# A change to a kernel

A Trainium2 kernel in raw Bass. Each change is traced through the code before it is run; then its result is given, and at the end why.

## The inputs

From the reference program:

~~~python
kernel_name = 'mk_adaln_d2_jaxref_r8_3f3a02'
~~~

The reference program's inputs, by name, type and shape:

~~~text
L0_attn_x: float32 [16, 256, 128]
L0_attn_Wq: float32 [128, 128]
L0_attn_bq: float32 [128]
L0_attn_Wk: float32 [128, 128]
L0_attn_bk: float32 [128]
L0_attn_Wv: float32 [128, 128]
L0_attn_bv: float32 [128]
L0_attn_Wo: float32 [128, 128]
L0_attn_bo: float32 [128]
L0_attn_dp_w1: float32 [128, 64]
L0_attn_dp_b1: float32 [64]
L0_attn_ln_g: float32 [64]
L0_attn_ln_b: float32 [64]
L0_attn_dp_w2: float32 [64, 1]
L0_attn_dp_b2: float32 [1]
L0_attn_g_w1: float32 [1, 16]
L0_attn_g_b1: float32 [16]
L0_attn_g_w2: float32 [16, 1]
L0_attn_g_b2: float32 [1]
L0_ffn_Wq: float32 [128, 128]
L0_ffn_bq: float32 [128]
L0_ffn_Wk: float32 [128, 128]
L0_ffn_bk: float32 [128]
L0_ffn_Wv: float32 [128, 128]
L0_ffn_bv: float32 [128]
L0_ffn_Wo: float32 [128, 128]
L0_ffn_bo: float32 [128]
L0_ffn_Wg: float32 [128, 8]
L0_ffn_bg: float32 [8]
L0_ffn_W1: float32 [8, 128, 512]
L0_ffn_b1: float32 [8, 512]
L0_ffn_W2: float32 [8, 512, 128]
L0_ffn_b2: float32 [8, 128]
L0_c: float32 [16, 128]
L0_wmod: float32 [128, 768]
L1_attn_qkv_w: float32 [384, 128]
L1_attn_qkv_b: float32 [384]
L1_attn_kn_g: float32 [8]
L1_attn_kn_b: float32 [8]
L1_attn_vn_g: float32 [8]
L1_attn_vn_b: float32 [8]
L1_attn_temperature: float32 [16, 1, 1]
L1_attn_attn_bias: float32 [16, 8, 8]
L1_attn_p1_w: float32 [128, 128]
L1_attn_p1_b: float32 [128]
L1_attn_p2_w: float32 [128, 128]
L1_attn_p2_b: float32 [128]
L1_ffn_w_router: float32 [128, 8]
L1_ffn_w1: float32 [8, 128, 512]
L1_ffn_w2: float32 [8, 512, 128]
L1_ffn_bias: float32 [1, 1, 128]
L1_c: float32 [16, 128]
L1_wmod: float32 [128, 768]
~~~

## The kernel

This version passes the check below. Parts that the changes do not touch are left out, as marked.

~~~python
from contextlib import ExitStack
import numpy as np
import concourse.bass as bass
from concourse import mybir
F32 = mybir.dt.float32
F32R = mybir.dt.float32r
BF16 = mybir.dt.bfloat16
I32 = mybir.dt.int32
ALU = mybir.AluOpType
ACT = mybir.ActivationFunctionType
X_AXIS = mybir.AxisListType.X
B, S, C = 16, 256, 128
P = 128
QUAD = P // 4
TOK = B * S
NT = TOK // P
TPB = S // P
HEADS, HD = 16, 8
HID = 64
GW = 16
NE, FF = 8, 512
FC = FF // P
CHUNK = 512
NCH = TOK // CHUNK
CT = CHUNK // P
TOPK = 2
CAP = TOPK * TOK // NE
SLOTS = NE * CAP
EPS = 1e-5
MASKED = -1e30
ROW = C + 2
MOD = 6
class Step:
    def __init__(self, engine, emit, after):
        self.engine, self.emit, self.after, self.signals, self.value = engine, emit, after, False, None
class Landed:
    def __init__(self, stream, value):
        self.stream, self.value = stream, value
class Stream:
    def __init__(self, sem):
        self.sem, self.count = sem, 0
class Queues:
    def __init__(self, nc, new_sem):
        self.nc = nc
        self.lists = {n: [] for n in ("tensor", "vector", "scalar", "gpsimd", "sync")}
        self.sems = {n: new_sem(f"done_{n}") for n in ("tensor", "vector", "scalar", "gpsimd")}
    def step(self, engine, emit, after=()):
        s = Step(engine, emit, list(after))
        for a in s.after:
            if isinstance(a, Step):
                a.signals = True
        self.lists[engine].append(s)
        return s
    def dma(self, engine, stream, emit, after=()):
        s = self.step(engine, emit, after)
        s.stream = stream
        stream.count += 16
        return Landed(stream, stream.count)
    def number(self):
        for name, steps in self.lists.items():
            n = 0
            for s in steps:
                if s.signals:
                    n += 1
                    s.value = n
    def play(self, name, eng):
        seen = {}
        for s in self.lists[name]:
# ... lines 69 to 81 left out
            if hasattr(s, "stream"):
                inst.then_inc(s.stream.sem, 16)
            elif s.signals:
                inst.then_inc(self.sems[name], 1)
class Ring:
    def __init__(self, ids):
        self.free = [(i, []) for i in ids]
    def take(self):
        return self.free.pop(0)
    def leave(self, i, steps):
        self.free.append((i, list(steps)))
    def lend(self, i):
        at = next(n for n, f in enumerate(self.free) if f[0] == i)
        return self.free.pop(at)[1]
def room(ring, n):
    while len(ring.free) < n:
        yield
class Lanes:
    def __init__(self, tasks, width):
        self.tasks, self.width, self.active = list(tasks), width, []
    def advance(self):
        while self.tasks and len(self.active) < self.width:
            self.active.append(self.tasks.pop(0))
        for t in list(self.active):
            try:
                next(t)
            except StopIteration:
                self.active.remove(t)
        return bool(self.tasks or self.active)
def interleave(tasks, width):
    lanes = Lanes(tasks, width)
    while lanes.advance():
        pass
def build(nc, a, out):
    ctx = ExitStack()
    with ctx:
        def sb(name, shape, dt=F32):
            return ctx.enter_context(nc.sbuf_tensor(name, shape, dt))
        def new_sem(name):
            return ctx.enter_context(nc.semaphore(name))
        q = Queues(nc, new_sem)
        def pe(emit, after=()):
            return q.step("tensor", emit, after)
        def dve(emit, after=()):
            return q.step("vector", emit, after)
        def act(emit, after=()):
            return q.step("scalar", emit, after)
        def pool(emit, after=()):
            return q.step("gpsimd", emit, after)
        def mm(o, l, r, start=True, stop=True, after=(), skip=False):
            return pe(lambda e: e.matmul(o, l, r, start=start, stop=stop, skip_group_check=skip), after)
        def stream(name):
            return Stream(new_sem(name))
        def load(st, dst, src, after=(), engine="sync"):
            return q.dma(engine, st, lambda e: e.dma_start(dst, src), after)
        x = sb("x", [P, NT, C])
        hT = sb("hT", [P, TOK])
        hT3 = hT[:, :].rearrange("p (t c) -> p t c", c=C)
        big1 = sb("big1", [P, NT * (C + HID)])
        VAW = HEADS * (HD + 1) + P // 4 - (HD + 1)
# ... lines 142 to 145 left out
        ew2 = sb("ew2", [P, NE, FC, C])
        QR = 4
# ... lines 148 to 150 left out
        ident = sb("ident", [P, P])
# ... lines 152 to 154 left out
        before = sb("before", [P, P], BF16)
        ones_b = sb("ones_b", [P, P], BF16)
        psum = ctx.enter_context(nc.psum_tensor("psum", [P, 8, CHUNK], F32))
        def bank(i, n=CHUNK):
            return psum[:, i, 0:n]
        psum_ring = Ring(range(8))
        tmp_ring = Ring(range(8))
        def T(k):
            if k < 8:
                return tmp[:, k, :]
            at = TOK + 5 * C + (k - 8) * CHUNK
            return big1[:, at:at + CHUNK]
        q_parts = nc.dram_tensor("q_parts", [P, 3, TOK], F32, kind="Internal").ap()
        k_parts = nc.dram_tensor("k_parts", [P, 3, TOK], F32, kind="Internal").ap()
        routed = nc.dram_tensor("routed", [SLOTS, ROW], F32, kind="Internal").ap()
        answers = nc.dram_tensor("answers", [TOPK * TOK, C], F32, kind="Internal").ap()
        s_col, s_w, s_late, s_rowp, s_ew = (stream(n) for n in ("cols", "weights", "late", "rows", "experts"))
# ... lines 172 to 185 left out
        XT = NT // len(s_x)
        x_in = []
        def load_x(i):
            x_in.append(load(s_x[i], x[:, XT * i:XT * (i + 1), :], xd[:, XT * i:XT * (i + 1), :]))
        load_x(0)
        COLS = {}
# ... lines 192 to 200 left out
        for name, at in COLS.items():
# ... lines 202 to 212 left out
        def col(name, i=0):
            return cols[:, COLS[name] + i:COLS[name] + i + 1]
        ROWS = {}
# ... lines 216 to 224 left out
        for name, (at, n) in ROWS.items():
# ... lines 226 to 231 left out
        def row(name):
            at, n = ROWS[name]
            return rows[:, at:at + n]
# ... lines 235 to 240 left out
        def select(t, pattern, mult, base, fill, cmp, after):
            return pool(lambda e: e.affine_select(out=t, in_=t, pattern=pattern, compare_op=cmp, fill=fill,
                                                  base=base, channel_multiplier=mult), after)
# ... lines 244 to 264 left out
        s_fill = stream("fill")
        PARTS = 4
# ... lines 267 to 294 left out
        mod_in[1] = load(s_mod[1], wmod, a["L1_wmod"], [wmod_read])
        def spread_gates(l, gb_free):
            for n in range(B // 4):
                i, free = psum_ring.take()
                for k in range(4):
                    b = 4 * n + k
                    t, tfree = tmp_ring.take()
                    rep = dve(lambda e, t=t, b=b: e.tensor_copy(
                        T(t)[:, 0:P], modT[:, l, 5, b:b + 1].to_broadcast([P, P])), mod_ready[l] + tfree)
                    last = mm(psum[:, i, k * C:(k + 1) * C], T(t)[:, 0:P], ident[:, :],
                              after=[rep, identity] + free)
                    tmp_ring.leave(t, [last])
                cp = act(lambda e, i=i, n=n: e.copy(
                    gb_tok[:, 4 * n:4 * n + 4, :].rearrange("p b c -> p (b c)"), bank(i)), [last] + gb_free)
                psum_ring.leave(i, [cp])
            return cp
# ... lines 311 to 313 left out
        LG = 8
# ... lines 315 to 329 left out
        rstd_ready = {}
        def statistics(kind, g, x_ready):
            t0 = LG * g
            while any(t // TPB not in x_ready for t in range(t0, t0 + LG)):
                yield
            for t in range(t0, t0 + LG):
                st = dve(lambda e, t=t: e.bn_stats(stats[:, t, :], x[:, t, :]), [x_ready[t // TPB]])
                if t % 2:
                    yield
            for t in range(t0, t0 + LG):
                ag = dve(lambda e, t=t: e.bn_aggr(mv[:, t, :], stats[:, t, :]), [st])
            yield
            v = mv[:, t0:t0 + LG, 1]
            ev = dve(lambda e: e.tensor_scalar(v, v, EPS, None, ALU.add), [ag])
            rstd_ready[kind, g] = yield from rsqrt(rstd[:, t0:t0 + LG], v, ln_tmp[:, t0:t0 + LG], [ev])
        def with_statistics(kind, tasks, x_ready):
            per = LG // TPB
            out = [statistics(kind, 0, x_ready)]
            for b in range(B):
                if b % per == 0 and b // per + 1 < B // per:
                    out.append(statistics(kind, b // per + 1, x_ready))
                out.append(tasks(b))
            return out
        def normalise(b, kind):
            l, second = kind
            t0 = TPB * b
            while (kind, t0 // LG) not in rstd_ready:
                yield
            rs = rstd_ready[kind, t0 // LG]
            yield from room(tmp_ring, 1)
            i, free = psum_ring.take()
            k, tfree = tmp_ring.take()
            for n in range(TPB):
                t = t0 + n
                z = T(k)[:, n * C:(n + 1) * C]
                zs = dve(lambda e, z=z, t=t: e.tensor_scalar(z, x[:, t, :], mv[:, t, 0:1], rstd[:, t:t + 1],
                                                             ALU.subtract, ALU.mult), [rs] + tfree)
                tr = pe(lambda e, z=z, n=n, i=i: e.transpose(psum[:, i, n * P:(n + 1) * P], z, ident[:, :]),
                        [zs, identity] + free)
            tmp_ring.leave(k, [tr])
            g = 3 * second
            w = act(lambda e: e.activation(hT[:, b * S:(b + 1) * S], psum[:, i, 0:S], ACT.Identity,
                                           bias=modT[:, l, g, b:b + 1], scale=modT[:, l, g + 1, b:b + 1]),
                    [tr] + mod_ready[l])
            psum_ring.leave(i, [w])
            return w
        hready = {}
        VW = C + HID
# ... lines 378 to 432 left out
        GT = CHUNK // HID
        gated = {}
# ... lines 435 to 457 left out
            def rep(name, w=HID):
                return row(name).unsqueeze(1).to_broadcast([P, GT, w])
# ... lines 460 to 496 left out
        order = tasks[:1]
# ... lines 498 to 511 left out
        stacked, stack_free = {}, [[] for _ in range(QR)]
        mrow_ready = {}
        q_src = q_parts.rearrange("(i r) a t -> a r i t", i=4)
        k_src = k_parts.rearrange("(i r) a t -> a r i t", i=4)
        def stack(b):
            r = b % QR
            ts = slice(b * S, (b + 1) * S)
            n = b * S // CHUNK
            free = [part3_filled] + stack_free[r]
            for p in range(PARTS - 1):
                dq = load(s_qs[r], q_stack[r][p:P:PARTS, :, :].bitcast(F32), q_src[p, :, :, ts],
                          qk_stored[(n, 0)] + free)
                dk = load(s_ks[r], k_stack[r][p:P:PARTS, :, :].bitcast(F32), k_src[p, :, :, ts],
                          qk_stored[(n, 1)] + free)
            if b >= QR:
                dq = load(s_qs[r], q_stack[r][PARTS - 1:P:QUAD, :, :].bitcast(F32),
                          zeros[0:4, :].unsqueeze(1).to_broadcast([4, 4, S]), free)
            stacked[b] = [dq, dk]
        pair = Ring([])
        for i in range(3):
            pair.leave(i, psum_ring.lend(2 * i) + psum_ring.lend(2 * i + 1))
        o_free = psum_ring.lend(6) + psum_ring.lend(7)
        p_ring = Ring([])
        for i in range(4):
            p_ring.leave(i, tmp_ring.lend(2 * i) + tmp_ring.lend(2 * i + 1))
        for i in range(4, 8):
            p_ring.leave(i, [gated[NT - 1]])
        def pair_of_tiles(i):
            if i < 4:
                return tmp[:, 2 * i:2 * i + 2, :]
            at = 2 * CHUNK * (i - 4)
            return big1[:, at:at + 2 * CHUNK].rearrange("p (j n) -> p j n", j=2)
        maxes = sb("maxes", [P, 2, TPB, 4, 4])
        m_hi = sb("m_hi", [HEADS, 2, S], F32R)
        max_in = {}
        def max_unit(b, u):
            r = b % QR
            s, free = pair.take()
            qb, jp = (0, u) if u < 2 else (1, (u - 2) % 2)
            width = P * (qb + 1)
# ... lines 552 to 568 left out
            max_in.setdefault(b, []).append(red)
        def max_rows(b):
            r = b % QR
            s, free = pair.take()
            for qb in range(TPB):
                src = maxes[:, b % 2, qb, :, :].rearrange("p i j -> p (i j)")
                tr = pe(lambda e, src=src, qb=qb: e.transpose(
                    psum[0:HEADS, 2 * s, qb * P:(qb + 1) * P], src, ident[:, :]), [max_in[b][-1]] + free)
            wait = mrow_ready.get(b - 2, [])
            cp = dve(lambda e: e.tensor_copy(m_hi[:, b % 2, :], psum[0:HEADS, 2 * s, 0:S]), [tr] + wait)
            pair.leave(s, [cp])
            for i in range(4):
                d = load(s_m[r], q_stack[r][3:P:32, i, :].bitcast(F32), m_hi[4 * i:4 * i + 4, b % 2, :].bitcast(F32),
                         [cp])
            mrow_ready[b] = [d]
        def exp_unit(b, u):
            r = b % QR
            s, free = pair.take()
            kb, jp = (0, u % 2) if u < 4 else (1, u - 4)
            width = P * (2 - kb)
            ii = range(2 * (u // 2), 2 * (u // 2) + 2) if kb == 0 else range(4)
            for jl in range(2):
                out_m = bank(2 * s + jl).rearrange("p (g k) -> p g k", k=width)[:, :, 0:P]
                mm(out_m, ident_b[:, :], mask_kq[:, 0:len(ii), :], start=True, stop=False,
                   after=free + mrow_ready[b], skip=True)
            for n, i in enumerate(ii):
                for jl in range(2):
                    j = 2 * jp + jl
                    rows_ = slice(32 * j, 32 * j + 32)
                    last = mm(psum[:, 2 * s + jl, n * width:(n + 1) * width],
                              k_stack[r][rows_, i, kb * P:(kb + 1) * P], q_stack[r][rows_, i, kb * P:S],
                              start=False, stop=True, skip=True)
            pi, pfree = p_ring.take()
            dst = pair_of_tiles(pi)
            ex = act(lambda e: e.activation(dst, psum[:, 2 * s:2 * s + 2, :], ACT.Exp, scale=float(HD) ** -0.5),
                     [last] + pfree)
            pair.leave(s, [ex])
            return (b, u, kb, jp, list(ii), width, pi, ex, last)
        def value_unit(unit):
            nonlocal o_free
            b, u, kb, jp, ii, width, pi, ex, _ = unit
            weights = pair_of_tiles(pi)
            for n, i in enumerate(ii):
                for jl in range(2):
                    c = 2 * jp + jl
                    at = (4 * i + c) * (HD + 1)
                    last = mm(psum[QUAD * c:QUAD * (c + 1), 6 + i // 2, (i % 2) * S + kb * P:(i % 2 + 1) * S],
                              va_flat[:, TPB * b + kb, at:at + QUAD], weights[:, jl, n * width:(n + 1) * width],
                              start=kb == 0 and i % 2 == 0, stop=True,
                              after=[ex, gated[TPB * b + kb], va_pad] + (o_free if u == 0 else []), skip=True)
            p_ring.leave(pi, [last])
            if u == 5:
                k, free = p_ring.take()
                cp = act(lambda e: e.copy(pair_of_tiles(k), psum[:, 6:8, :]), [last] + free)
                o_free = [cp]
                turn[b] = (k, cp)
            return last
        turn = {}
        def turn_batch(b):
            k, cp = turn.pop(b)
            s, free = pair.take()
            for i in range(4):
                for qb in range(TPB):
                    at = (i % 2) * S + qb * P
                    tr = pe(lambda e, i=i, qb=qb, at=at: e.transpose(
                        psum[:, 2 * s + qb, i * P:(i + 1) * P], pair_of_tiles(k)[:, i // 2, at:at + P], ident[:, :]),
                        [cp] + free)
            p_ring.leave(k, [tr])
            o = psum[:, 2 * s:2 * s + 2, :].rearrange("p t (h d) -> p t h d", d=QUAD)
            rc = dve(lambda e: e.reciprocal(recip[:, b % 2, :, :], o[:, :, :, HD]), [tr])
            dst = hT3[:, TPB * b:TPB * (b + 1), :].rearrange("p t (h d) -> p t h d", d=HD)
            for qb in range(TPB):
                nm = dve(lambda e, qb=qb: e.tensor_tensor(
                    dst[:, qb, :, :], o[:, qb, :, 0:HD],
                    recip[:, b % 2, qb, :].unsqueeze(2).to_broadcast([P, HEADS, HD]), ALU.mult), [rc])
            pair.leave(s, [nm])
            attn_out[b] = nm
        recip = sb("recip", [P, 2, TPB, HEADS])
        attn_out = {}
        LEAD = 9
        for b in range(min(QR, B)):
            stack(b)
        m_next = 0
        def advance_max():
            nonlocal m_next
            if m_next < 6 * B:
                max_unit(m_next // 6, m_next % 6)
                m_next += 1
# ... lines 657 to 660 left out
        e1 = pool(lambda e: e.memset(empty_row[:, :], 0.0))
        e2 = pool(lambda e: e.memset(empty_row[:, C:C + 1], float(TOPK * TOK)), [e1])
        answers_z = answers.rearrange("(n p) c -> p n c", p=P)
        routed_z = routed.rearrange("(n p) c -> p n c", p=P)
        PIECE = SLOTS // P // 4
        background = [(s_ew, ew1[:, 0:4, :], a["L0_ffn_W1"][0:4].rearrange("e p f -> p e f")),
                      (s_ew, ew1[:, 4:8, :], a["L0_ffn_W1"][4:8].rearrange("e p f -> p e f")),
                      (s_ew, ew2[:, 0:4, :, :], a["L0_ffn_W2"][0:4].rearrange("e (k p) c -> p e k c", p=P)),
                      (s_ew, ew2[:, 4:8, :, :], a["L0_ffn_W2"][4:8].rearrange("e (k p) c -> p e k c", p=P))]
        for n in range(4):
            ns = slice(n * PIECE, (n + 1) * PIECE)
            background.append((s_fill, answers_z[:, ns, :], zeros[:, 0:C].unsqueeze(1).to_broadcast([P, PIECE, C])))
            background.append((s_fill, routed_z[:, ns, :], empty_row[:, :].unsqueeze(1).to_broadcast([P, PIECE, ROW])))
        landed = {}
        for _ in range(LEAD):
            advance_max()
        max_rows(0)
        rows_done = 1
        DELAY = 2
        waiting = []
        for e in range(6 * B):
            b, u = divmod(e, 6)
            advance_max()
            if u == 3 and background:
                st, dst, src = background.pop(0)
                landed[st] = load(st, dst, src, [e2])
            if rows_done < B and (m_next >= 6 * (rows_done + 1) + 1 or m_next == 6 * B):
                max_rows(rows_done)
                rows_done += 1
            for done in list(turn):
                turn_batch(done)
            if len(waiting) == DELAY:
                unit = waiting.pop(0)
                lv = value_unit(unit)
            waiting.append(exp_unit(b, u))
            if u == 5 and b + QR < B:
                stack_free[b % QR] = [waiting[-1][-1]]
                stack(b + QR)
        for unit in waiting:
            va_read = value_unit(unit)
        turn_batch(B - 1)
        ew_in = landed[s_ew]
        answers_zero = routed_empty = fills_in = landed[s_fill]
        for i in range(3):
            free = pair.lend(i)
            for k in (2 * i, 2 * i + 1):
                psum_ring.leave(k, free)
        for k in (6, 7):
            psum_ring.leave(k, o_free)
        for i in range(4):
            free = p_ring.lend(i)
            for k in (2 * i, 2 * i + 1):
                tmp_ring.leave(k, free)
        w_raw = big1[:, TOK:TOK + 5 * C].rearrange("p (g c) -> p g c", c=C)
        s_raw = stream("weights1")
        load(s_raw, w_raw[:, 0:3, :], a["L1_attn_qkv_w"].rearrange("(g p) c -> p g c", p=P), [va_read])
        load(s_raw, w_raw[:, 3, :], a["L1_attn_p1_w"])
        w_raw_in = load(s_raw, w_raw[:, 4, :], a["L1_attn_p2_w"])
        for k in range(8, 10):
            tmp_ring.leave(k, [va_read])
        LANES = 5
        small = sb("small", [P, 2, MOD, B])
        def gated_bias(l, g, name, slot):
            return dve(lambda e: e.tensor_scalar(small[:, l, slot, :], modT[:, l, g, :], col(name), None, ALU.mult),
                       mod_ready[l] + [cols_in])
        bo_ready = gated_bias(0, 2, "L0_attn_bo", 0)
        def add_back(n, src_tmp, ready):
            i, free = psum_ring.take()
            for k in range(CT):
                tr = pe(lambda e, k=k, i=i: e.transpose(psum[:, i, k * P:(k + 1) * P],
                                                       src_tmp[:, k * P:(k + 1) * P], ident[:, :]), ready + free)
            xs = x[:, CT * n:CT * (n + 1), :]
            ad = dve(lambda e, i=i: e.tensor_tensor(xs, xs, bank(i).rearrange("p (t c) -> p t c", c=C), ALU.add),
                     [tr])
            psum_ring.leave(i, [ad])
            return tr, ad
        x1 = {}
        for n in range(NCH):
            i, free = psum_ring.take()
            for k in range(CT):
                t = CT * n + k
                tr = pe(lambda e, k=k, t=t, i=i: e.transpose(psum[:, i, k * P:(k + 1) * P], hT3[:, t, :],
                                                            ident[:, :]), [attn_out[t // TPB]] + free)
            k, tfree = tmp_ring.take()
            cp = act(lambda e, k=k, i=i: e.copy(T(k)[:, :], bank(i)), [tr] + tfree)
            psum_ring.leave(i, [cp])
            j, free = psum_ring.take()
            pr = mm(bank(j), wo[:, :], T(k)[:, :], after=[cp, late_in] + free)
            k2, tfree2 = tmp_ring.take()
            for h in range(2):
                b = 2 * n + h
                sc = act(lambda e, k2=k2, j=j, b=b, h=h: e.activation(
                    T(k2)[:, h * S:(h + 1) * S], psum[:, j, h * S:(h + 1) * S], ACT.Identity,
                    bias=small[:, 0, 0, b:b + 1], scale=modT[:, 0, 2, b:b + 1]), [pr, bo_ready] + tfree2)
            tmp_ring.leave(k, [pr])
            psum_ring.leave(j, [sc])
            tr, ad = add_back(n, T(k2)[:, :], [sc])
            tmp_ring.leave(k2, [tr])
            x1[2 * n] = x1[2 * n + 1] = ad
        xpT = big1[:, 0:TOK]
        gates_tok = spread_gates(0, [part3_filled, fills_in])
        fvec = sb("fvec", [P, LANES, 4, TPB])
        xp_ready = {}
        FS = 1.0 / float(np.sqrt(C))
        att_done = {}
        def mixture_attention(b):
            bs = slice(b * S, (b + 1) * S)
            hr = yield from normalise(b, (0, 1))
            yield
            yield from room(psum_ring, 3)
            i, free = psum_ring.take()
            for w in range(2):
                last = mm(psum[:, i, w * S:(w + 1) * S], fw[:, w, :], hT[:, bs], after=[hr] + free)
            yield from room(tmp_ring, 1)
            kq, f1 = tmp_ring.take()
            act(lambda e, kq=kq, i=i: e.activation(T(kq)[:, 0:S], psum[:, i, 0:S], ACT.Identity,
                                                   bias=col("L0_ffn_bq")), [last] + f1)
            qk = act(lambda e, kq=kq, i=i: e.activation(T(kq)[:, S:2 * S], psum[:, i, S:2 * S], ACT.Identity,
                                                        bias=col("L0_ffn_bk")))
            psum_ring.leave(i, [qk])
            yield
            yield from room(psum_ring, 3)
            i, free = psum_ring.take()
            for n in range(TPB):
                last = mm(psum[:, i, n * C:(n + 1) * C], hT[:, b * S + n * P:b * S + (n + 1) * P], fw[:, 2, :],
# ... lines 786 to 792 left out
                row("L0_ffn_bv").unsqueeze(1).to_broadcast([P, TPB, C]), ALU.add), [last] + f2)
            psum_ring.leave(i, [vr])
            yield
            yield from room(psum_ring, 3)
            i, free = psum_ring.take()
            for n in range(TPB):
                last = mm(psum[:, i, n * S:(n + 1) * S], T(kq)[:, n * P:(n + 1) * P], T(kq)[:, S:2 * S],
# ... lines 800 to 816 left out
            for n in range(TPB):
                sc = dve(lambda e, n=n, fv=fv, kp=kp: e.tensor_scalar(
                    T(kp)[:, n * S:(n + 1) * S], T(kp)[:, n * S:(n + 1) * S], fv[:, 3, n:n + 1], None,
                    ALU.mult), [rc])
            yield
            yield from room(psum_ring, 3)
            i, free = psum_ring.take()
            for kb in range(TPB):
                for qb in range(TPB):
                    tr = pe(lambda e, kb=kb, qb=qb, kp=kp, i=i: e.transpose(
                        psum[:, i, kb * S + qb * P:kb * S + (qb + 1) * P],
                        T(kp)[:, qb * S + kb * P:qb * S + (kb + 1) * P], ident[:, :]), [sc] + free)
            tmp_ring.leave(kp, [tr])
            yield from room(tmp_ring, 1)
            kt, f4 = tmp_ring.take()
            yield
            cp = act(lambda e, kt=kt, i=i: e.copy(T(kt)[:, :], bank(i)), [tr] + f4)
            psum_ring.leave(i, [cp])
            yield
            yield from room(psum_ring, 3)
            i, free = psum_ring.take()
            for kb in range(TPB):
                last = mm(psum[:, i, 0:S], vt[:, kb, :], T(kt)[:, kb * S:(kb + 1) * S], start=kb == 0,
# ... lines 840 to 844 left out
            yield
            cp = act(lambda e, ka=ka, i=i: e.copy(T(ka)[:, 0:S], psum[:, i, 0:S]), [last] + f5)
            psum_ring.leave(i, [cp])
            yield
            yield from room(psum_ring, 3)
            i, free = psum_ring.take()
            last = mm(psum[:, i, 0:S], fw[:, 3, :], T(ka)[:, 0:S], after=[cp] + free)
            tmp_ring.leave(ka, [last])
# ... lines 853 to 880 left out
        def mixture_gates(g):
            while (g + 1) * LG // TPB - 1 not in xp_ready:
                yield
            yield from room(psum_ring, 3)
            i, free = psum_ring.take()
            for m in range(LG):
                t = g * LG + m
                last = mm(psum[:, i, m * NE:(m + 1) * NE], xpT[:, t * P:(t + 1) * P], wg[:, :],
                          after=[xp_ready[t // TPB]] + free)
            ts = slice(g * LG, (g + 1) * LG)
            r = yield from softmax8(gates[:, ts, :], LG, gmax[:, ts], i, last, row("L0_ffn_bg"))
            for t in range(g * LG, (g + 1) * LG):
                gates_ready[t] = r
        def add_mixed(n):
            while 2 * n + 1 not in xp_ready:
                yield
            yield
            yield from room(tmp_ring, 1)
            k, tfree = tmp_ring.take()
            for h in range(2):
                b = 2 * n + h
                sc = pool(lambda e, b=b, h=h: e.tensor_scalar(
                    T(k)[:, h * S:(h + 1) * S], xpT[:, b * S:(b + 1) * S], modT[:, 0, 5, b:b + 1], None, ALU.mult),
                    [xp_ready[b]] + tfree)
                yield
            yield
            tr, ad = add_back(n, T(k)[:, :], [sc])
            tmp_ring.leave(k, [tr])
            x1_mixed[2 * n] = x1_mixed[2 * n + 1] = ad
        x1_mixed = {}
        y = hT3
        gT = sb("gT", [NE, 2, CHUNK])
        gT_free = [[], []]
        y_ready = {}
        def start_sums(n):
            while CT * n + CT - 1 not in gates_ready:
                yield
            yield from room(psum_ring, 3)
            i, free = psum_ring.take()
            for k in range(CT):
                t = CT * n + k
                tr = pe(lambda e, k=k, t=t: e.transpose(psum[0:NE, i, k * P:(k + 1) * P], gates[:, t, :],
                                                        ident[:, :]), [gates_ready[t]] + free)
            yield
            g = gT[:, n % 2, :]
            cp = act(lambda e: e.copy(g, psum[0:NE, i, :]), [tr] + gT_free[n % 2])
            psum_ring.leave(i, [cp])
            yield
            yield from room(psum_ring, 3)
            j, free = psum_ring.take()
            for k in range(CT):
                last = mm(psum[:, j, k * C:(k + 1) * C], g[:, k * P:(k + 1) * P], b2[:, :], after=[cp, late_in] + free)
            gT_free[n % 2] = [last]
            yield
            cp = act(lambda e: e.copy(hT[:, n * CHUNK:(n + 1) * CHUNK], bank(j)), [last] + chunk_read(n))
            psum_ring.leave(j, [cp])
            for k in range(CT):
                y_ready[CT * n + k] = cp
        def chunk_read(n):
            return [xp_ready[2 * n], xp_ready[2 * n + 1]]
        order = []
        for t in with_statistics((0, 1), mixture_attention, x1):
            order.append(t)
            if t.__name__ == "mixture_attention":
                b = sum(o.__name__ == "mixture_attention" for o in order) - 1
                if b * TPB % LG == LG - TPB:
                    g = b * TPB // LG
                    order.append(mixture_gates(g))
                    for n in range(g * LG // CT, (g + 1) * LG // CT):
                        order += [add_mixed(n), start_sums(n)]
        ahead = Lanes(order, 4)
        hid = big2[:, 0:2 * FC * CHUNK].rearrange("p (r f t) -> p r f t", r=2, f=FC)
        hid_ring = Ring([])
        for r in range(2):
            hid_ring.leave(r, [va_read])
        behind, slots_passed = Lanes([], 1), 0
        def pace():
            nonlocal slots_passed
            slots_passed += 1
            if slots_passed % 2:
                ahead.advance()
            behind.advance()
        def up(e_, n, src, src_ready, func):
            r, hfree = hid_ring.take()
            done = []
            for f in range(FC):
                i, free = psum_ring.take()
                last = mm(bank(i), ew1[:, e_, f * P:(f + 1) * P], src, after=[src_ready] + free + ew_ready)
                done.append(func(i, r, f, e_, last, hfree))
                pace()
            return r, done
        def down(e_, r, done):
            i, free = psum_ring.take()
            for k in range(CT):
                for f in range(FC):
                    last = mm(psum[:, i, k * C:(k + 1) * C], hid[:, r, f, k * P:(k + 1) * P], ew2[:, e_, f, :],
                              start=f == 0, stop=f == FC - 1, after=done + free)
                pace()
            hid_ring.leave(r, [last])
            return i, last
        def relu(i, r, f, e_, last, hfree):
            s = act(lambda e: e.activation(hid[:, r, f, :], bank(i), ACT.Relu,
                                           bias=col("L0_ffn_b1", e_ * FC + f)), [last] + hfree)
            psum_ring.leave(i, [s])
            return s
        ew_ready = [ew_in]
        def mix(n, e_, i, last):
            for k in range(CT):
                t = CT * n + k
                s = dve(lambda e, k=k, t=t: e.scalar_tensor_tensor(
                    y[:, t, :], psum[:, i, k * C:(k + 1) * C], gates[:, t, e_:e_ + 1], y[:, t, :], ALU.mult, ALU.add),
                    [last, y_ready[t]])
                y_ready[t] = s
            psum_ring.leave(i, [s])
# ... lines 995 to 1018 left out
        def centre(t, ready):
            t3 = t.rearrange("p (g d) -> p g d", d=HD)
            s1 = dve(lambda e: e.tensor_reduce(cen[:, :], t3, X_AXIS, ALU.add), ready)
            s2 = dve(lambda e: e.tensor_scalar(cen[:, :], cen[:, :], 1.0 / HD, None, ALU.mult), [s1])
            return dve(lambda e: e.tensor_tensor(t3, t3, cen[:, :].unsqueeze(2).to_broadcast([P, G2, HD]),
                                                 ALU.subtract), [s2])
# ... lines 1025 to 1171 left out
        RG = LG
        sc = sb("scores", [P, NT, NE])
# ... lines 1174 to 1176 left out
        for e_ in range(NE):
# ... lines 1178 to 1183 left out
        TAB = TOK + 5 * C + 2 * CHUNK
        def carve(n):
            return big1[:, TAB + n * RG * NE:TAB + (n + 1) * RG * NE]
# ... lines 1187 to 1194 left out
        ROWS_AT = 2 * FC * CHUNK
# ... lines 1196 to 1200 left out
        def over(t):
            return t.unsqueeze(2).to_broadcast([P, RG, NE])
        def wide(t):
            return t[:, :].unsqueeze(1).to_broadcast([P, RG, NE])
# ... lines 1205 to 1316 left out
        order = []
# ... lines 1318 to 1329 left out
        for n in range(NCH + 1):
            for e_ in range(NE):
# ... lines 1332 to 1337 left out
                if pending:
# ... lines 1339 to 1341 left out
                    if pe_ == NE - 1:
                        sums_ready[pn] = [y_ready[CT * pn + k] for k in range(CT)]
                pending = (n, e_, r, done)
        s_ew2 = stream("experts1")
        load(s_ew2, ew1[:, :, :], a["L1_ffn_w1"].rearrange("e p f -> p e f"), [last_l0])
        ew1_in = load(s_ew2, ew2[:, :, :, :], a["L1_ffn_w2"].rearrange("e (k p) c -> p e k c", p=P))
        while behind.advance():
            pass
        gates_tok = spread_gates(1, [x2[b] for b in range(B)])
        all_sent = rows_sent[0] + rows_sent[1]
        UNITS = SLOTS // CHUNK
        RINGS = 4
        xb = big1[:, 0:RINGS * CT * ROW].rearrange("p (r n c) -> p r n c", r=RINGS, c=ROW)
        ans_buf = hT[:, 0:RINGS * CHUNK].rearrange("p (r n c) -> p r n c", r=RINGS, c=C)
        to = sb("to", [P, RINGS, CT], I32)
# ... lines 1357 to 1362 left out
        xb_in, to_in = {}, {}
        def fetch(unit):
            k = unit % RINGS
            xb_in[unit] = load(s_xb[k], xb[:, k, :, :], routed_v[unit], all_sent + xb_left[k])
            to_in[unit] = dve(lambda e: e.tensor_copy(to[:, k, :], xb[:, k, :, C]), [xb_in[unit]] + ans_sent[k])
        def feature_major(unit):
            k = unit % RINGS
            i, free = psum_ring.take()
            for m in range(CT):
                tr = pe(lambda e, m=m: e.transpose(psum[:, i, m * P:(m + 1) * P], xb[:, k, m, 0:C], ident[:, :]),
                        [xb_in[unit]] + free)
            kx, tfree = tmp_ring.take()
            cp = dve(lambda e: e.tensor_copy(T(kx)[:, :], bank(i)), [tr] + tfree)
            psum_ring.leave(i, [cp])
            return kx, cp
        def gelu(i, r, f, e_, last, hfree):
            s = act(lambda e: e.activation(hid[:, r, f, :], bank(i), ACT.Gelu_apprx_tanh), [last] + hfree)
            psum_ring.leave(i, [s])
            return s
        def answer(unit, r, done):
            k = unit % RINGS
            i, last = down(unit * CHUNK // CAP, r, done)
# ... lines 1385 to 1397 left out
        AHEAD = 2
        for unit in range(AHEAD):
# ... lines 1400 to 1402 left out
        for unit in range(UNITS):
# ... lines 1404 to 1444 left out
        def _(eng):
            q.play("sync", eng)
            for st in [s_res, s_fill] + s_part + s_sc + s_out:
                eng.wait_ge(st.sem, st.count)
        @block.tensor
        def _(eng):
            q.play("tensor", eng)
        @block.vector
        def _(eng):
            q.play("vector", eng)
        @block.scalar
        def _(eng):
            q.play("scalar", eng)
        @block.gpsimd
        def _(eng):
            q.play("gpsimd", eng)
def kernel(**inputs):
# ... lines 1462 to 1465 left out
    for name, value in inputs.items():
        v = np.ascontiguousarray(value)
        arrays[f"in_{name}"] = v
        aps[name] = nc.dram_tensor(f"in_{name}", v.shape, mybir.dt.from_np(v.dtype), kind="ExternalInput").ap()
    out = nc.dram_tensor("out", (B, S, C), F32, kind="ExternalOutput").ap()
# ... lines 1471 to 1474 left out
~~~

## The check

Each version is built for the chip and then run in the instruction-level simulator with its race detector on. The run must end, and the outputs must be finite and agree with the reference within bounds. A version can fail by a data race, a semaphore race, a deadlock, NaN or inf, wrong values, a read of memory that it has not written, or a refusal by the build. The simulator fills memory that was never written with NaN and refuses most reads of bytes that still belong to an earlier tile.

## Change 1, to the kernel above

~~~diff
--- before.py
+++ after.py
@@ -528,18 +528,20 @@
                           zeros[0:4, :].unsqueeze(1).to_broadcast([4, 4, S]), free)
             stacked[b] = [dq, dk]
         pair = Ring([])
-        for i in range(3):
+        for i in range(2):
             pair.leave(i, psum_ring.lend(2 * i) + psum_ring.lend(2 * i + 1))
         o_free = psum_ring.lend(6) + psum_ring.lend(7)
         p_ring = Ring([])
-        for i in range(4):
+        for i in range(2):
             p_ring.leave(i, tmp_ring.lend(2 * i) + tmp_ring.lend(2 * i + 1))
-        for i in range(4, 8):
+        for i in range(2, 5):
             p_ring.leave(i, [gated[NT - 1]])
+        for k in range(8, 10):
+            tmp_ring.leave(k, [gated[NT - 1]])
         def pair_of_tiles(i):
-            if i < 4:
+            if i < 2:
                 return tmp[:, 2 * i:2 * i + 2, :]
-            at = 2 * CHUNK * (i - 4)
+            at = 2 * CHUNK * (i - 1)
             return big1[:, at:at + 2 * CHUNK].rearrange("p (j n) -> p j n", j=2)
         maxes = sb("maxes", [P, 2, TPB, 4, 4])
         m_hi = sb("m_hi", [HEADS, 2, S], F32R)
@@ -672,52 +674,11 @@
             background.append((s_fill, answers_z[:, ns, :], zeros[:, 0:C].unsqueeze(1).to_broadcast([P, PIECE, C])))
             background.append((s_fill, routed_z[:, ns, :], empty_row[:, :].unsqueeze(1).to_broadcast([P, PIECE, ROW])))
         landed = {}
-        for _ in range(LEAD):
-            advance_max()
-        max_rows(0)
-        rows_done = 1
-        DELAY = 2
-        waiting = []
-        for e in range(6 * B):
-            b, u = divmod(e, 6)
-            advance_max()
-            if u == 3 and background:
-                st, dst, src = background.pop(0)
-                landed[st] = load(st, dst, src, [e2])
-            if rows_done < B and (m_next >= 6 * (rows_done + 1) + 1 or m_next == 6 * B):
-                max_rows(rows_done)
-                rows_done += 1
-            for done in list(turn):
-                turn_batch(done)
-            if len(waiting) == DELAY:
-                unit = waiting.pop(0)
-                lv = value_unit(unit)
-            waiting.append(exp_unit(b, u))
-            if u == 5 and b + QR < B:
-                stack_free[b % QR] = [waiting[-1][-1]]
-                stack(b + QR)
-        for unit in waiting:
-            va_read = value_unit(unit)
-        turn_batch(B - 1)
-        ew_in = landed[s_ew]
-        answers_zero = routed_empty = fills_in = landed[s_fill]
-        for i in range(3):
-            free = pair.lend(i)
-            for k in (2 * i, 2 * i + 1):
-                psum_ring.leave(k, free)
-        for k in (6, 7):
-            psum_ring.leave(k, o_free)
-        for i in range(4):
-            free = p_ring.lend(i)
-            for k in (2 * i, 2 * i + 1):
-                tmp_ring.leave(k, free)
         w_raw = big1[:, TOK:TOK + 5 * C].rearrange("p (g c) -> p g c", c=C)
         s_raw = stream("weights1")
-        load(s_raw, w_raw[:, 0:3, :], a["L1_attn_qkv_w"].rearrange("(g p) c -> p g c", p=P), [va_read])
+        load(s_raw, w_raw[:, 0:3, :], a["L1_attn_qkv_w"].rearrange("(g p) c -> p g c", p=P), [gated[NT - 1]])
         load(s_raw, w_raw[:, 3, :], a["L1_attn_p1_w"])
         w_raw_in = load(s_raw, w_raw[:, 4, :], a["L1_attn_p2_w"])
-        for k in range(8, 10):
-            tmp_ring.leave(k, [va_read])
         LANES = 5
         small = sb("small", [P, 2, MOD, B])
         def gated_bias(l, g, name, slot):
@@ -735,30 +696,39 @@
             psum_ring.leave(i, [ad])
             return tr, ad
         x1 = {}
-        for n in range(NCH):
+        def project_out(n):
+            while 2 * n + 1 not in attn_out:
+                yield
+            yield from room(tmp_ring, 2)
+            yield from room(psum_ring, 1)
             i, free = psum_ring.take()
             for k in range(CT):
                 t = CT * n + k
-                tr = pe(lambda e, k=k, t=t, i=i: e.transpose(psum[:, i, k * P:(k + 1) * P], hT3[:, t, :],
-                                                            ident[:, :]), [attn_out[t // TPB]] + free)
+                tr = pe(lambda e, k=k, t=t: e.transpose(psum[:, i, k * P:(k + 1) * P], hT3[:, t, :], ident[:, :]),
+                        [attn_out[t // TPB]] + free)
             k, tfree = tmp_ring.take()
-            cp = act(lambda e, k=k, i=i: e.copy(T(k)[:, :], bank(i)), [tr] + tfree)
+            yield
+            cp = act(lambda e: e.copy(T(k)[:, :], bank(i)), [tr] + tfree)
             psum_ring.leave(i, [cp])
+            yield
+            yield from room(psum_ring, 1)
             j, free = psum_ring.take()
             pr = mm(bank(j), wo[:, :], T(k)[:, :], after=[cp, late_in] + free)
+            yield from room(tmp_ring, 1)
             k2, tfree2 = tmp_ring.take()
             for h in range(2):
                 b = 2 * n + h
-                sc = act(lambda e, k2=k2, j=j, b=b, h=h: e.activation(
+                sc = act(lambda e, b=b, h=h: e.activation(
                     T(k2)[:, h * S:(h + 1) * S], psum[:, j, h * S:(h + 1) * S], ACT.Identity,
                     bias=small[:, 0, 0, b:b + 1], scale=modT[:, 0, 2, b:b + 1]), [pr, bo_ready] + tfree2)
+                yield
             tmp_ring.leave(k, [pr])
             psum_ring.leave(j, [sc])
+            yield from room(psum_ring, 1)
             tr, ad = add_back(n, T(k2)[:, :], [sc])
             tmp_ring.leave(k2, [tr])
             x1[2 * n] = x1[2 * n + 1] = ad
         xpT = big1[:, 0:TOK]
-        gates_tok = spread_gates(0, [part3_filled, fills_in])
         fvec = sb("fvec", [P, LANES, 4, TPB])
         xp_ready = {}
         FS = 1.0 / float(np.sqrt(C))
@@ -767,7 +737,7 @@
             bs = slice(b * S, (b + 1) * S)
             hr = yield from normalise(b, (0, 1))
             yield
-            yield from room(psum_ring, 3)
+            yield from room(psum_ring, 1)
             i, free = psum_ring.take()
             for w in range(2):
                 last = mm(psum[:, i, w * S:(w + 1) * S], fw[:, w, :], hT[:, bs], after=[hr] + free)
@@ -779,7 +749,7 @@
                                                         bias=col("L0_ffn_bk")))
             psum_ring.leave(i, [qk])
             yield
-            yield from room(psum_ring, 3)
+            yield from room(psum_ring, 1)
             i, free = psum_ring.take()
             for n in range(TPB):
                 last = mm(psum[:, i, n * C:(n + 1) * C], hT[:, b * S + n * P:b * S + (n + 1) * P], fw[:, 2, :],
@@ -793,7 +763,7 @@
                 row("L0_ffn_bv").unsqueeze(1).to_broadcast([P, TPB, C]), ALU.add), [last] + f2)
             psum_ring.leave(i, [vr])
             yield
-            yield from room(psum_ring, 3)
+            yield from room(psum_ring, 1)
             i, free = psum_ring.take()
             for n in range(TPB):
                 last = mm(psum[:, i, n * S:(n + 1) * S], T(kq)[:, n * P:(n + 1) * P], T(kq)[:, S:2 * S],
@@ -819,7 +789,7 @@
                     T(kp)[:, n * S:(n + 1) * S], T(kp)[:, n * S:(n + 1) * S], fv[:, 3, n:n + 1], None,
                     ALU.mult), [rc])
             yield
-            yield from room(psum_ring, 3)
+            yield from room(psum_ring, 1)
             i, free = psum_ring.take()
             for kb in range(TPB):
                 for qb in range(TPB):
@@ -833,7 +803,7 @@
             cp = act(lambda e, kt=kt, i=i: e.copy(T(kt)[:, :], bank(i)), [tr] + f4)
             psum_ring.leave(i, [cp])
             yield
-            yield from room(psum_ring, 3)
+            yield from room(psum_ring, 1)
             i, free = psum_ring.take()
             for kb in range(TPB):
                 last = mm(psum[:, i, 0:S], vt[:, kb, :], T(kt)[:, kb * S:(kb + 1) * S], start=kb == 0,
@@ -846,7 +816,7 @@
             cp = act(lambda e, ka=ka, i=i: e.copy(T(ka)[:, 0:S], psum[:, i, 0:S]), [last] + f5)
             psum_ring.leave(i, [cp])
             yield
-            yield from room(psum_ring, 3)
+            yield from room(psum_ring, 1)
             i, free = psum_ring.take()
             last = mm(psum[:, i, 0:S], fw[:, 3, :], T(ka)[:, 0:S], after=[cp] + free)
             tmp_ring.leave(ka, [last])
@@ -881,7 +851,7 @@
         def mixture_gates(g):
             while (g + 1) * LG // TPB - 1 not in xp_ready:
                 yield
-            yield from room(psum_ring, 3)
+            yield from room(psum_ring, 1)
             i, free = psum_ring.take()
             for m in range(LG):
                 t = g * LG + m
@@ -903,7 +873,7 @@
                     T(k)[:, h * S:(h + 1) * S], xpT[:, b * S:(b + 1) * S], modT[:, 0, 5, b:b + 1], None, ALU.mult),
                     [xp_ready[b]] + tfree)
                 yield
-            yield
+            yield from room(psum_ring, 1)
             tr, ad = add_back(n, T(k)[:, :], [sc])
             tmp_ring.leave(k, [tr])
             x1_mixed[2 * n] = x1_mixed[2 * n + 1] = ad
@@ -915,7 +885,7 @@
         def start_sums(n):
             while CT * n + CT - 1 not in gates_ready:
                 yield
-            yield from room(psum_ring, 3)
+            yield from room(psum_ring, 1)
             i, free = psum_ring.take()
             for k in range(CT):
                 t = CT * n + k
@@ -926,7 +896,7 @@
             cp = act(lambda e: e.copy(g, psum[0:NE, i, :]), [tr] + gT_free[n % 2])
             psum_ring.leave(i, [cp])
             yield
-            yield from room(psum_ring, 3)
+            yield from room(psum_ring, 1)
             j, free = psum_ring.take()
             for k in range(CT):
                 last = mm(psum[:, j, k * C:(k + 1) * C], g[:, k * P:(k + 1) * P], b2[:, :], after=[cp, late_in] + free)
@@ -939,16 +909,54 @@
         def chunk_read(n):
             return [xp_ready[2 * n], xp_ready[2 * n + 1]]
         order = []
-        for t in with_statistics((0, 1), mixture_attention, x1):
-            order.append(t)
-            if t.__name__ == "mixture_attention":
-                b = sum(o.__name__ == "mixture_attention" for o in order) - 1
-                if b * TPB % LG == LG - TPB:
-                    g = b * TPB // LG
-                    order.append(mixture_gates(g))
-                    for n in range(g * LG // CT, (g + 1) * LG // CT):
-                        order += [add_mixed(n), start_sums(n)]
-        ahead = Lanes(order, 4)
+        for g in range(NT // LG):
+            chunks = range(g * LG // CT, (g + 1) * LG // CT)
+            order += [project_out(n) for n in chunks] + [statistics((0, 1), g, x1)]
+            order += [mixture_attention(b) for b in range(g * LG // TPB, (g + 1) * LG // TPB)]
+            order += [mixture_gates(g)] + [task(n) for n in chunks for task in (add_mixed, start_sums)]
+        ahead = Lanes(order, 3)
+        for _ in range(LEAD):
+            advance_max()
+        max_rows(0)
+        rows_done = 1
+        DELAY = 2
+        waiting = []
+        for e in range(6 * B):
+            b, u = divmod(e, 6)
+            advance_max()
+            ahead.advance()
+            if u == 3 and background:
+                st, dst, src = background.pop(0)
+                landed[st] = load(st, dst, src, [e2])
+            if rows_done < B and (m_next >= 6 * (rows_done + 1) + 1 or m_next == 6 * B):
+                max_rows(rows_done)
+                rows_done += 1
+            for done in list(turn):
+                turn_batch(done)
+            if len(waiting) == DELAY:
+                unit = waiting.pop(0)
+                value_unit(unit)
+            ahead.advance()
+            waiting.append(exp_unit(b, u))
+            if u == 5 and b + QR < B:
+                stack_free[b % QR] = [waiting[-1][-1]]
+                stack(b + QR)
+        for unit in waiting:
+            va_read = value_unit(unit)
+        turn_batch(B - 1)
+        ew_in = landed[s_ew]
+        answers_zero = routed_empty = fills_in = landed[s_fill]
+        for i in range(2):
+            free = pair.lend(i)
+            for k in (2 * i, 2 * i + 1):
+                psum_ring.leave(k, free)
+        for k in (6, 7):
+            psum_ring.leave(k, o_free)
+        for i in range(2):
+            free = p_ring.lend(i)
+            for k in (2 * i, 2 * i + 1):
+                tmp_ring.leave(k, free)
+        gates_tok = spread_gates(0, [part3_filled, fills_in, stacked[B - 1][0]])
         hid = big2[:, 0:2 * FC * CHUNK].rearrange("p (r f t) -> p r f t", r=2, f=FC)
         hid_ring = Ring([])
         for r in range(2):
~~~

### Trace

1. The hunks, in order.
- Ring setup: `pair` shrinks from 3 to 2 bank pairs (banks 0-3), and banks 4 and 5 stay in `psum_ring`. `p_ring` goes from 8 entries to 5: entries 0, 1 in `tmp` slots 0-3, entries 2-4 in `big1`. `tmp_ring` keeps slots 4-7 and gains 8, 9.
- The attention loop moves below the definitions. The `w_raw` load waits on `gated[NT - 1]`, not `va_read`.
- The out-projection loop becomes the generator `project_out`. `spread_gates(0, ...)` moves after the loop with one more wait.
- `room(psum_ring, 3)` becomes `room(psum_ring, 1)` in the mixture tasks.
- `order` is rebuilt by groups of 8 tiles, with 3 lanes, and `ahead.advance()` runs twice per attention unit.
- After the loop, 2 pairs and 2 `p_ring` entries are returned.

2. Addresses in `big1`. It has NT * (C + HID) = 32 * 192 = 6144 columns. The new `at = 2 * CHUNK * (i - 1)` gives entry 2 columns 1024-2047, entry 3 2048-3071 and entry 4 3072-4095. `w_raw` takes 4096-4735, and `T(8)`, `T(9)` take 4736-5759. These are disjoint and within bounds. Columns 0-1023 are no longer used by the weights.

3. Is the early use of columns 4096-5759 ordered? Before, it followed the last value matmul. Now it follows `gated[NT - 1]`, the wait already used for the weight pairs in the same array. No weight entry reaches 4096, so no attention unit reads there. The producer of `gated` is partly left out, so the reader of the last raw tiles is not visible; nothing printed contradicts the wait.

4. Psum rings. `psum_ring` lent 0-3, 6, 7 and keeps 4, 5. `project_out` holds one bank over a yield, and guards its second take and `add_back` with `room(psum_ring, 1)`. `add_mixed` guards its `add_back` likewise, but holds no bank over a yield. `normalise` has only `yield from room(tmp_ring, 1)` before `psum_ring.take()`. Could the ring be empty there? It would need both other lanes holding a bank across a yield; the transpose stage does hold one (`kt` is taken, then `yield`, then `cp`). For the first group, batches 0 and 1 normalise in the same advance and leave their banks before returning, so the ring has room. Later alignments depend on left-out lines, so an empty pop is possible but not shown.

5. Is hT safe? `turn_batch(b)` writes hT tiles 2b, 2b+1. `project_out` transposes those tiles after `attn_out`, and `normalise` rewrites the same columns only after statistics that wait for `x1`, which follows `add_back`, whose matmul-queue work comes after these transposes. TensorE completes in program order, so this closes.

6. Are the weights loaded for the earlier mixture matmuls? `project_out` waits on `late_in` in its `wo` matmul, and the later TensorE work sits behind that in program order. This does not regress from before.

7. Does `gates_tok` clash? `spread_gates(0, ...)` comes after the loop and waits for `fills_in` and the last zero load of batch 15. Batches 12-14 load on other streams, but their matmuls and exps waited for them, and the ScalarE copy follows those exps in its FIFO. It is also a wait added, not removed.

8. Now `xpT = big1[:, 0:TOK]`, columns 0-4095. `add_mixed` and `mixture_gates` read `xpT[:, b * S:(b + 1) * S]` after `xp_ready[b]`, so `mixture_attention(b)` fills columns 256b to 256b+255. Batches 0-3 fill 0-1023, which is free. Batch 4 fills 1024-1279, inside entry 2; batches 8 and 12 enter entries 3 and 4. In the old order every attention unit was emitted before any mixture task. Does anything now keep batch 4 behind the attention loop?

9. Timing by emission. Value unit (b, 5) is emitted at e = 6b + 7, and `turn_batch(b)` at e = 6b + 8. So `attn_out[1]` appears at e = 14, `attn_out[3]` at 26, `attn_out[7]` at 50. `project_out(1)` ends near e = 29, statistics of group 0 near e = 33. Batches 0-2 enter the lanes. The printed part of `mixture_attention` has about ten yields; with the left-out ones perhaps 15-25, at two advances per unit, about 8-13 units. Batches 0-2 end around e = 41-46 and batch 3 around 50-60.

10. Then gates, add_mixed and start_sums for group 0 run, and `project_out(2)`, `project_out(3)`, already supplied by e = 50. Statistics of group 1 end around e = 60-72, and batch 4 stores its result around e = 70-88. The loop runs to e = 95 and `p_ring` entry 2 keeps cycling: five entries, each taken again about every five units.

11. Does a tmp shortage stall the lanes until the loop ends? Six slots serve three lanes. `project_out` holds at most two, and a mixture task drops `kp` before `kt`. The first two tasks enter together and the third one advance later, so a full standstill is not suggested, though takes in left-out lines could cause one.

12. Is there a wait that orders the store of batch 4 against entry 2? The printed task has waits only on its own chain (`hr`, `last`, `cp`), and the diff adds no `p_ring` release to it. `exp_unit` waits on `pfree`, which holds only the previous value matmul, never `xp_ready`. After the store, the next exp into `pair_of_tiles(2)` overwrites columns 1024-2047 while `mixture_gates(1)` and `add_mixed(2)` still read them. Also the store may land while value matmuls read the weights. The lane code has no gate at group 1: `for g in range(NT // LG)` enqueues all four groups at once.

13. Weighing. The most serious fault is the overlap of `xpT` for batches 4 and up with the weight pairs of the running attention loop; only an unusually slow lane schedule would hide it. An unordered access pair would be reported before values are compared, with corrupted values behind it. An empty psum ring in `normalise` is second and only possible. The forecast is a data race in `big1`.

Verdict before the run: it fails with a data race (chance of passing: 24 in 100).

### Result

The version failed with a data race.

~~~text
RaceCondition: Single-core race (core 0)
WRITE(big1) without proper synchronization with prior op WRITE(big1) which is Activation instruction #207, but this WRITE is only synchronized with Activation instructions through #206.
Prior Instruction I-9999 : ACT Activation wait:S[done_tensor]>=361 out=[dt.float32@big1_set+1024:[[6144, 128], [1, 1024]]] in=[dt.float32@psum_set:[[4096, 128], [1, 1024]], 0, 0.3535533905932738, 0] func=ActivationFunctionType.Exp  update:S[done_scalar]++1
Current Instruction I-7145 : DVE TensorScalarPtr out=[dt.float32@big1_set+1280:[[6144, 128], [1, 256]]] in=[dt.float32@psum_set+2048:[[4096, 128], [1, 256]], dt.float32@cols_set+37:[[75, 128], [1, 1]], dt.float32@hT_set+1280:[[4096, 128], [1, 256]]] op0=AluOpType.add reverse0=False op1=AluOpType.add reverse1=False apply_transpose=False is_tensor_scalar_addr=False is_scalar_tensor_tensor=True is_tensor_tensor_scan=False negate_second_output=False  update:S[done_vector]++1
~~~

## Trying a fix

Step 12 found it: the DVE write at `big1` 1280-1535 is `xpT` of batch 5, inside the Exp's 1024-2047, `pair_of_tiles(2)`. Batches from 4 must be emitted after the last value matmul; `attn_out[B - 1]` marks that, and TensorE order then covers their stores.

~~~diff
--- before.py
+++ after.py
@@ -735,4 +735,6 @@
         att_done = {}
         def mixture_attention(b):
+            while (b + 1) * S > 2 * CHUNK and B - 1 not in attn_out:
+                yield
             bs = slice(b * S, (b + 1) * S)
             hr = yield from normalise(b, (0, 1))
~~~

Batches 0-3 stay in the free columns 0-1023 and still run inside the loop. Later ones start after `turn_batch(B - 1)`, so their matmuls stand behind every value matmul on TensorE. Held tasks own no bank or slot, and `turn_batch(B - 1)` is emitted outside the lanes without waiting for them, so the held tasks cannot lock the lanes. The failing version was emitted without an empty pop, and the later batches now meet a fuller ring. A race hidden behind this one, likely in left-out lines, is the remaining risk. Chance of passing: 82 in 100.

The patched version passed the check.

The run confirms that holding batches 4-15 until the last value matmul is emitted closes the race; the patched version was not run on a chip. It cures the fault but orders more than needed: whole tasks wait, not just their stores, and the overlap of those batches with the loop is given up. Three held batches also fill the three lanes, so every task queued behind them waits for the end of the loop too. "Must be emitted" is too strong, since weight entries kept outside the columns of `xpT`, where memory allows, would also do. `normalise` still takes a bank without `room(psum_ring, 1)`; mending that is untested.

## Why change 1 failed

Two engines' accesses to the same bytes, at least one a write, need a semaphore order; the message and the code's `after` lists show that rule. Before the change, every mixture matmul was emitted behind the last value matmul, so TensorE's program order protected the stores. The line of the store is left out; the message shows that it reads PSUM bank 4, so it has to follow a matmul of its own task. A chip could be harmed too: the Trainium skill's architecture overview calls unsynced concurrent access to the same memory a real hazard. Corrupted values were not shown.

The trace in hindsight. Steps 8 and 12 decided it: the overlap and the missing wait.

Step 12's "`pfree`, which holds only the previous value matmul" is false: `turn_batch` also leaves `[tr]`, and entries 2-4 start with `gated[NT - 1]`. Its "waits only on its own chain" is too narrow: the task also waits for the last users of the bank and slots that it takes (`free`, `f1` to `f5`). During the loop the attention units use none of these banks and slots, and the message shows that those waits do not order the store behind the Exp #207 either: it is synchronized with Activation instructions only through #206.

Steps 9 and 10 guessed the timing from left-out yields. The result settles that the lanes got far enough during the loop. The build completed, so the empty `psum_ring` pop of step 4 did not occur; the patched version keeps that unguarded take and passed.

To carry over. When work that used to follow a loop is interleaved with it, compare the column ranges of every alias of a shared buffer. Then check that each overlapping pair of accesses, at least one of them a write, has an order that replaces the old emission order.
